# A change to a kernel

A Trainium2 kernel in raw Bass. Each change is traced through the code before it is run; then its result is given, and at the end why.

## The inputs

From the reference program:

~~~python
kernel_name = 'mk_perceiver_d1_seqx_r8_3adc09'
~~~

The reference program's inputs, by name, type and shape:

~~~text
x: float32 [128, 32, 128]
ctx_1024: float32 [128, 257, 128]
mask_Bx1xSxS2_bf0: bool [128, 1, 32, 257]
L0_xattn_wq_w: float32 [128, 128]
L0_xattn_wq_b: float32 [128]
L0_xattn_wk_w: float32 [128, 128]
L0_xattn_wk_b: float32 [128]
L0_xattn_wv_w: float32 [128, 128]
L0_xattn_wv_b: float32 [128]
L0_xattn_wo_w: float32 [128, 128]
L0_xattn_wo_b: float32 [128]
L0_xattn_ln_g: float32 [128]
L0_xattn_ln_b: float32 [128]
L0_attn_Wq: float32 [128, 128]
L0_attn_bq: float32 [128]
L0_attn_Wk: float32 [128, 128]
L0_attn_bk: float32 [128]
L0_attn_Wv: float32 [128, 128]
L0_attn_bv: float32 [128]
L0_attn_Wpos: float32 [128, 128]
L0_attn_Wout: float32 [128, 128]
L0_attn_bout: float32 [128]
L0_attn_u_bias: float32 [16, 8]
L0_attn_v_bias: float32 [16, 8]
L0_attn_ln_gamma: float32 [128]
L0_attn_ln_beta: float32 [128]
L0_ffn_router_w: float32 [128, 8]
L0_ffn_router_b: float32 [8]
L0_ffn_routed_w1: float32 [8, 128, 64]
L0_ffn_routed_w3: float32 [8, 128, 64]
L0_ffn_routed_w2: float32 [8, 64, 128]
L0_ffn_shared_w1: float32 [2, 128, 64]
L0_ffn_shared_w3: float32 [2, 128, 64]
L0_ffn_shared_w2: float32 [2, 64, 128]
~~~

## The kernel

This version passes the check below. Parts that the changes do not touch are left out, as marked.

~~~python
import math
import numpy as np
import concourse.bass as bass
from concourse import mybir
NB, S, D = 128, 32, 128
S2 = 257
ARENA = 13900
HEADS, HD = 16, 8
P = 128
BT = P // S
TILES = NB // BT
GT = 4
PR = 4
HG = P // S
POS = 2 * S - 1
EXPERTS, HID, SHARED = 8, 64, 2
FR, FS = EXPERTS * HID, SHARED * HID
FF = FR + FS
CHUNKS = FF // P
EPS = 1e-5
DK = float(np.float32(np.sqrt(np.float16(HD))) + np.float32(1e-8))
GW = D + 1
OW = 36
WEIGHT_BLOCKS = [
# ... lines 25 to 31 left out
ROW_BLOCKS = [("xbv", D), ("xbo", D), ("ln_g", D), ("ln_b", D), ("abv", D), ("abo", D), ("rb", EXPERTS)]
def offsets(blocks):
    at, out = 0, {}
    for name, n in blocks:
        out[name] = (at, n)
        at += n
    return out, at
WEIGHT_AT, WEIGHT_COLS = offsets(WEIGHT_BLOCKS)
ROW_AT, ROW_COLS = offsets(ROW_BLOCKS)
def perceiver_kernel(nc, x, ctx_main, ctx_last, mask, weights, rows, out, pos_scratch, v_scratch):
    f32 = mybir.dt.float32
    ALU = mybir.AluOpType
    ACT = mybir.ActivationFunctionType
    AX = mybir.AxisListType.X
    from contextlib import ExitStack
    ctx = ExitStack()
    with ctx:
        def sb(name, shape, dt=f32):
            return ctx.enter_context(nc.sbuf_tensor(name, shape, dt))
        def sem(name):
            return ctx.enter_context(nc.semaphore(name))
        w_sb = sb("w_sb", [P, WEIGHT_COLS])
        row_sb = sb("row_sb", [P, ROW_COLS])
        def W(name):
            at, n = WEIGHT_AT[name]
            return w_sb[:, at:at + n]
        def ROW(name):
            at, n = ROW_AT[name]
            return row_sb[:, at:at + n]
        x_all = sb("x_all", [P, TILES, D])
        q_all = sb("q_all", [P, NB, S])
        k_all = sb("k_all", [P, NB * S])
# ... lines 64 to 66 left out
        xbq_s, xbv_n, qu_b, qv_b = (cols[:, n:n + 1] for n in range(4))
        bk_heads = sb("bk_heads", [P, P])
        pos_blk = sb("pos_blk", [P, HEADS, POS])
        mask_sb = sb("mask_sb", [P, S * S2 // 4])
        pos_st = mask_sb[:, 0:PR * HEADS * S].rearrange("p (r n) -> p r n", r=PR)
        flag = sb("flag", [P, 2])
        flag_tile = sb("flag_tile", [P, TILES])
        k_blk = sb("k_blk", [P, 2, HEADS, GT * P])
        v_blk = sb("v_blk", [P, 2, BT, HG, OW])
        arena = sb("arena", [P, ARENA])
        def phase():
            at = [0]
            def part(name, shape):
                n = int(np.prod(shape[1:]))
                assert at[0] + n <= ARENA, name
                flat = arena[0:shape[0], at[0]:at[0] + n]
                at[0] += n
                names = [f"d{k}" for k in range(len(shape) - 1)]
                if len(names) == 1:
                    return flat
                return flat.rearrange(f"p ({' '.join(names)}) -> p {' '.join(names)}", **dict(zip(names[1:], shape[2:])))
            return part
# ... lines 89 to 117 left out
        xn = cross_part("xn", [P, 2, D])
        xnt = cross_part("xnt", [P, 2, P])
        v_st = cross_part("v_st", [P, 2, D])
        qv = sb("qv", [P, 2, NB])
        pos_sb = attend_part("pos_sb", [P, 2, GT, HEADS * S])
        v_rep = attend_part("v_rep", [P, 2, GT * BT, D])
        qu = attend_part("qu", [P, 2, P])
        sc = attend_part("sc", [P, 2, HEADS * S])
        mx = attend_part("mx", [P, 2, HEADS])
        z_sb = attend_part("z_sb", [P, 2, HEADS * S])
        e_sb = attend_part("e_sb", [P, 2, HEADS * S])
        et = attend_part("et", [P, 2, HG, P])
        rden = attend_part("rden", [P, 2, HG, HG])
        cn = attend_part("cn", [P, 2, D])
        cnt = attend_part("cnt", [P, 2, P])
# ... lines 133 to 152 left out
        bank = [ctx.enter_context(nc.psum_tensor(f"bank{n}", [P, 512], f32)) for n in range(8)]
# ... lines 154 to 171 left out
        v_stored = [sem("v_stored0"), sem("v_stored1")]
        qv_done, p_ps, p_done = sem("qv_done"), sem("p_ps"), sem("p_done")
        pos_stored = [sem(f"pos_stored{r}") for r in range(PR)]
        pos_in = [sem("pos_in0"), sem("pos_in1")]
        vrep_in = [sem("vrep_in0"), sem("vrep_in1")]
        kblk_in = [sem("kblk_in0"), sem("kblk_in1")]
        vblk_done, xb_done, qu_done, s_ps, sc_done, mx_done, z_done, e_done = (
            sem(n) for n in ("vblk_done", "xb_done", "qu_done", "s_ps", "sc_done", "mx_done", "z_done", "e_done"))
        et_ps, et_done, o_ps, rden_done, cn_done, cnt_ps, cnt_done, a_ps, x_att = (
            sem(n) for n in ("et_ps", "et_done", "o_ps", "rden_done", "cn_done", "cnt_ps", "cnt_done", "a_ps", "x_att"))
# ... lines 182 to 190 left out
        out_tok = out.rearrange("(t b) s d -> t (b s) d", b=BT)
        def at(buf, t):
            return buf[:, bass.ds(t, 1), :].rearrange("p o n -> p (o n)")
        def dram_at(ap, t):
            return ap[bass.ds(t, 1)].rearrange("o p n -> (o p) n")
        def pipeline(eng, step, depth, unroll=2):
            peel = -(-depth // unroll) * unroll
            for i in range(peel):
                step(i, i % unroll, lambda k, i=i: i >= k)
            with eng.Fori(0, (TILES - peel) // unroll) as turn:
                for n in range(unroll):
                    step(unroll * turn + (peel + n), n, lambda k: True)
            for i in range(TILES, TILES + depth):
                step(i, i % unroll, lambda k, i=i: i - k < TILES)
        def rounds(eng, body, total, ring=2):
            for slot in range(ring):
                body(slot, slot, True)
            with eng.Fori(0, total // ring - 1) as turn:
                for slot in range(ring):
                    body(ring * turn + (ring + slot), slot, False)
        def loads_in(t, slot, n, ring=2):
            return t * (16 // ring * n) + (16 * n - 16 // ring * n * slot)
        def group_in(t, m, n):
            return (t - m) * (2 * n) + 16 * n
        def cap(count):
            return min(count, TILES) if isinstance(count, int) else count
        def is_step(i, n):
            return isinstance(i, int) and i == n
        block = ctx.enter_context(nc.Block())
        @block.sync
        def _(sp):
            sp.dma_start(x_all[:], x_tok).then_inc(x_in, 16)
            sp.dma_start(w_sb[:], weights).then_inc(weights_in, 16)
            sp.dma_start(row_sb[:], rows.partition_broadcast(P)).then_inc(weights_in, 16)
            def load_context(i, slot, on):
                if on(0):
                    if on(2):
                        sp.wait_ge(g_ps, 2 * i - 2)
                    sp.dma_start(c_sb[:, slot, :, :, 0:D], ctx_main[bass.ds(i, 1)].rearrange("o p b c d -> (o p) b c d")).then_inc(ctx_in[slot], 16)
                    sp.dma_start(cl_sb[:, slot, :, 0:D], ctx_last[bass.ds(i, 1)]).then_inc(ctx_in[slot], 16)
                if is_step(i, 1):
                    sp.dma_start(mask_sb[:].bitcast(mybir.dt.uint8), mask).then_inc(mask_in, 16)
                if on(8):
                    sp.wait_ge(v_done, i - 7)
                    sp.dma_start(dram_at(v_scratch, i - 8), v_st[:, slot, :]).then_inc(v_stored[slot], 16)
            sp.wait_ge(ones_set, 1)
            sp.wait_ge(last_ones_set, 1)
            pipeline(sp, load_context, 8)
            pos_tok = pos_scratch.rearrange("(t b) i n -> t (b i) n", b=BT)
            v_tok = v_scratch.rearrange("t (b j) d -> j (t b) d", b=BT)
            def store_position(i, slot):
                sp.wait_ge(p_done, i + 3)
                sp.dma_start(pos_scratch[:, bass.ds(i, 1), :].rearrange("b o n -> b (o n)"), pos_st[:, slot, :]).then_inc(pos_stored[slot], 16)
            def load_keys(g, slot, h):
                sp.dma_start(k_blk[HD * h:HD * h + HD, slot, h, :],
                             k_all[HD * h:HD * h + HD, bass.ds(g * (GT * P), GT * P)]).then_inc(kblk_in[slot], 16)
            def load_values(g, slot):
                for h in range(HG):
                    sp.dma_start(v_rep[S * h:S * h + S, slot, :, :], v_tok[:, bass.ds(g * (GT * BT), GT * BT), :]).then_inc(vrep_in[slot], 16)
            with sp.Fori(0, S // 2 // PR) as turn:
                for slot in range(PR):
                    store_position(PR * turn + slot, slot)
            sp.wait_ge(k_done, TILES)
            sp.wait_ge(zeros_set, 1)
            for i in range(S // 2, S):
                store_position(i, i % PR)
                load_keys(0, 0, i - S // 2)
            for s in range(2):
                sp.wait_ge(v_stored[s], 16 * TILES // 2)
            load_values(0, 0)
            for s in range(PR):
                sp.wait_ge(pos_stored[s], 16 * S // PR)
            sp.wait_ge(zeros_set, 2)
            def load_group(g, slot, first):
                if not first:
                    sp.wait_ge(sc_done, GT * g - GT)
                sp.dma_start(pos_sb[:, slot, :, :], pos_tok[bass.ds(g * GT, GT)].rearrange("t p n -> p t n")).then_inc(pos_in[slot], 16)
                if is_step(g, 0):
                    return
                if not first:
                    sp.wait_ge(s_ps, GT * g - GT)
                for h in range(HEADS):
                    load_keys(g, slot, h)
                if not first:
                    sp.wait_ge(vblk_done, GT * g - GT)
                load_values(g, slot)
            rounds(sp, load_group, TILES // GT)
            with sp.Fori(0, TILES // 2) as pair:
                for slot in range(2):
                    t = 2 * pair + slot
                    sp.wait_ge(x_out, t + 1)
                    sp.dma_start(dram_at(out_tok, t), at(x_all, t)).then_inc(out_stored[slot], 16)
            for s in range(2):
                sp.wait_ge(out_stored[s], 16 * TILES // 2)
        @block.gpsimd
        def _(pool):
# ... lines 287 to 292 left out
            def cross(i, slot, on):
# ... lines 294 to 297 left out
                if on(1):
                    pool.wait_ge(x1_done, i)
                    pool.tensor_tensor(at(x1b, i - 1), x1[:, other, :], ROW("xbo"), ALU.add).then_inc(x1b_done, 1)
                if on(4):
                    pool.wait_ge(ven_done, i - 3)
# ... lines 303 to 306 left out
                if on(5):
                    pool.wait_ge(yn_done, i - 4)
                    pool.tensor_tensor(fin[:, other, :], yn[:, other, :], ROW("ln_g"), ALU.mult).then_inc(fin_mul, 1)
                    pool.wait_ge(fin_mul, i - 4)
                    pool.tensor_tensor(fin2[:, other, :], fin[:, other, :], ROW("ln_b"), ALU.add).then_inc(fin_add, 1)
                    pool.wait_ge(fin_add, i - 4)
                    pool.tensor_tensor(at(x_all, i - 5), at(x_all, i - 5), fin2[:, other, :], ALU.add).then_inc(x_new, 1)
            pipeline(pool, cross, 6)
            for s in range(2):
                pool.memset(k_blk[:, s], 0.0).then_inc(zeros_set, 1)
            pool.wait_ge(ct_done, TILES)
            for s in range(2):
                pool.tensor_copy(v_blk[:, s, :, :, 32:OW].rearrange("p b g o -> p (b g) o"),
                                 W("ones4").unsqueeze(1).broadcast_to([P, BT * HG, 4])).then_inc(zeros_set, 1)
            pool.wait_ge(x_new, TILES)
            pool.wait_ge(xn_done, TILES)
            def spread(t, n, on):
                slot, group, r = n % 2, n // GT, n % GT
                if r == 0:
                    pool.wait_ge(vrep_in[group], group_in(t, n, HG))
                if on(2):
                    pool.wait_ge(o_ps, t - 1)
                pool.tensor_tensor(v_blk[:, slot, :, :, 0:32], v_rep[:, group, BT * r:BT * r + BT, :].rearrange("p b (g n) -> p b g n", g=HG),
                                   W("vmask").unsqueeze(1).unsqueeze(1).broadcast_to([P, BT, HG, 32]), ALU.mult).then_inc(vblk_done, 1)
                pool.tensor_tensor(at(x_all, t), at(x_all, t), ROW("abo"), ALU.add).then_inc(xb_done, 1)
            for t in range(2 * GT):
                spread(t, t, lambda k, t=t: t >= k)
            with pool.Fori(0, TILES // (2 * GT) - 1) as turn:
                for n in range(2 * GT):
                    spread(2 * GT * turn + (2 * GT + n), n, lambda k: True)
            def gate(i, slot, on):
                if on(0):
                    pool.wait_ge(ve3_done, i + 1)
                    pool.tensor_tensor(rs3[:, slot:slot + 1], ve3[:, slot:slot + 1], half[:], ALU.pow).then_inc(rs3_done, 1)
                if on(2):
                    pool.wait_ge(sg_done, i - 1)
                    pool.wait_ge(gates_done, i - 1)
                    pool.tensor_tensor(sgg[:, slot, :].rearrange("p (e n) -> p e n", e=EXPERTS), sg[:, slot, 0:FR].rearrange("p (e n) -> p e n", e=EXPERTS),
                                       gates[:, slot, :].unsqueeze(2).broadcast_to([P, EXPERTS, HID]), ALU.mult).then_inc(sgg_done, 1)
            pipeline(pool, gate, 2)
        @block.scalar
        def _(act):
            act.wait_ge(weights_in, 32)
            act.wait_ge(cols_set, 4)
            def cross(i, slot, on):
                if on(0):
                    act.wait_ge(xt_ps, i + 1)
                    act.activation(x1t[:, slot, :], bank[0][:, 0:P], ACT.Copy).then_inc(xt_done, 1)
                    if on(2):
                        act.wait_ge(vs_ps, i - 1)
                    act.wait_ge(g_ps, 2 * i + 1)
                    act.activation(g_sb[:, slot, 0:2, :], bank[2][:, 0:2 * GW].rearrange("p (b n) -> p b n", b=2), ACT.Copy).then_inc(g_done, 1)
                    if on(2):
                        act.wait_ge(c_ps, i - 1)
                    act.wait_ge(qt_ps, i + 1)
                    act.activation(qt[:, slot, :], bank[0][:, P:2 * P], ACT.Identity, bias=xbq_s, scale=1.0 / DK).then_inc(qt_done, 1)
                if on(5):
                    s = (slot + 1) % 2
# ... lines 365 to 367 left out
                    act.wait_ge(xnt_ps, i - 4)
                    act.activation(xnt[:, s, :], bank[7][:, 0:P], ACT.Identity, bias=W("beta"), scale=W("gamma")).then_inc(xnt_done, 1)
                if on(0):
                    act.wait_ge(g_ps, 2 * i + 2)
                    act.activation(g_sb[:, slot, 2:4, :], bank[3][:, 0:2 * GW].rearrange("p (b n) -> p b n", b=2), ACT.Copy).then_inc(g_done, 1)
                if on(5):
                    act.wait_ge(qk_ps, i - 4)
                    act.activation(q_all[:, bass.ds((i - 5) * BT, BT), :].rearrange("p b s -> p (b s)"), bank[7][:, P:2 * P], ACT.Copy).then_inc(q_done, 1)
                    act.activation(k_all[:, bass.ds((i - 5) * P, P)], bank[7][:, 2 * P:3 * P], ACT.Identity, bias=W("abk")).then_inc(k_done, 1)
            pipeline(act, cross, 7)
            act.wait_ge(q_done, TILES)
            with act.Fori(0, S // 2) as pair:
                for slot in range(2):
                    i = 2 * pair + slot
                    act.wait_ge(p_ps, i + 1)
                    act.activation(qv[:, slot, :], q_all[:, :, bass.ds(i, 1)].rearrange("p b o -> p (b o)"), ACT.Identity, bias=qv_b).then_inc(qv_done, 1)
            def attend(i, n, on):
                slot = n % 2
                if on(0):
                    if on(2):
                        act.wait_ge(s_ps, i - 1)
                    act.activation(qu[:, slot, :], q_all[:, bass.ds(i * BT, BT), :].rearrange("p b s -> p (b s)"), ACT.Identity, bias=qu_b).then_inc(qu_done, 1)
                if on(2):
                    act.wait_ge(z_done, i - 1)
                    if on(4):
                        act.wait_ge(et_ps, i - 3)
                    act.activation(e_sb[:, slot, :], z_sb[:, slot, :], ACT.Exp, scale=1.0 / math.sqrt(HD)).then_inc(e_done, 1)
                    act.wait_ge(et_ps, i - 1)
                    if on(4):
                        act.wait_ge(o_ps, i - 3)
                    act.activation(et[:, slot, :, :].rearrange("p g n -> p (g n)"), bank[2 + slot][:, :], ACT.Copy).then_inc(et_done, 1)
                if on(3):
                    s = (slot + 1) % 2
                    act.wait_ge(cnt_ps, i - 2)
                    if on(5):
                        act.wait_ge(a_ps, i - 4)
                    act.activation(cnt[:, s, :], bank[5][:, 0:P], ACT.Copy).then_inc(cnt_done, 1)
            pipeline(act, attend, 5)
            def feed(i, slot, on):
                if on(0):
                    act.wait_ge(x3t_ps, i + 1)
                    if on(2):
                        act.wait_ge(ffb_ps, i - 1)
                    act.activation(x3t[:, slot, :], bank[6][:, 0:P], ACT.Copy).then_inc(x3t_done, 1)
                if on(2):
                    act.wait_ge(ht_ps, i - 1)
                    if on(4):
                        act.wait_ge(f_ps, i - 3)
                    act.activation(ht[:, slot, 512:FF], bank[2 + 2 * slot][:, 2 * FS:3 * FS], ACT.Copy)
                    act.activation(ht[:, slot, 0:512], bank[3][:, :], ACT.Copy).then_inc(ht_done, 1)
                if on(0):
                    act.wait_ge(dz_done, i + 1)
                    act.activation(th[:, slot:slot + 1], dz[:, slot:slot + 1], ACT.Tanh, scale=0.5).then_inc(th_done, 1)
                    if on(2):
                        act.wait_ge(h_done, i - 1)
                        act.wait_ge(sgg_done, i - 1)
                    act.wait_ge(ab_ps, i + 1)
                    act.activation(sg[:, slot, 0:FR], bank[0][:, :], ACT.Silu)
                    act.wait_ge(ffb_ps, i + 1)
                    act.activation(sg[:, slot, FR:FF], bank[2 + 2 * slot][:, 0:FS], ACT.Silu).then_inc(sg_done, 1)
            pipeline(act, feed, 4)
        @block.vector
        def _(dve):
# ... lines 431 to 441 left out
            def moments(slot, src, stat, mv, ve, st_sem, mv_sem, ve_sem, count, scale, eps):
                dve.bn_stats(stat[:, slot, :], src).then_inc(st_sem, 1)
                dve.wait_ge(st_sem, count)
                dve.nop(nofuse=True)
                dve.bn_aggr(mv[:, slot, :], stat[:, slot, :]).then_inc(mv_sem, 1)
                dve.wait_ge(mv_sem, count)
                dve.tensor_scalar(ve[:, slot:slot + 1], mv[:, slot, 1:2], scale, eps, ALU.mult, ALU.add).then_inc(ve_sem, 1)
            def mask_flags():
                dve.wait_ge(mask_in, 16)
                dve.tensor_reduce(flag[:, 0:1], mask_sb[:].bitcast(mybir.dt.int32), AX, ALU.max).then_inc(flag_set, 1)
                dve.wait_ge(flag_set, 1)
                dve.tensor_scalar(flag[:, 1:2], flag[:, 0:1], 0.0, None, ALU.is_gt).then_inc(flag_set, 1)
                dve.wait_ge(flag_set, 2)
                dve.tensor_scalar(flag_tile[:], W("batch_tile"), flag[:, 1:2], None, ALU.mult).then_inc(ftile_set, 1)
            def mask_poison():
                dve.wait_ge(poison_sum, 1)
                dve.tensor_scalar(poison[:], bank[6][:, 0:TILES], -3.0e38, 3.0e38, ALU.mult, ALU.mult).then_inc(poison_set, 1)
                dve.wait_ge(poison_set, 1)
            def cross(i, slot, on):
# ... lines 461 to 490 left out
                if on(7):
                    dve.wait_ge(v_ps, i - 6)
                    if on(9):
                        dve.wait_ge(v_stored[other], loads_in(i - 9, other, 1))
                    dve.tensor_tensor(v_st[:, other, :], bank[6][:, P:2 * P], ROW("abv"), ALU.add).then_inc(v_done, 1)
                if on(2):
                    dve.wait_ge(t_ps, i - 1)
                    for b in range(BT):
                        dve.scalar_tensor_tensor(t_sb[:, slot, b, :], ROW("xbv"), g_sb[:, slot, b, D:GW],
                                                 bank[4][:, b * D:(b + 1) * D], ALU.mult, ALU.add).then_inc(t_done, 1)
                if on(3):
                    dve.wait_ge(c_ps, i - 2)
                    dve.wait_ge(rv_done, i - 2)
                    dve.tensor_tensor(ct_sb[:, other, :], bank[5][:, P:2 * P], rv_sb[:, other, :], ALU.add).then_inc(ct_done, 1)
                if on(2):
                    dve.wait_ge(vs_ps, i - 1)
                    dve.tensor_scalar(vs_sb[:, slot, :], bank[1][:, P:P + BT], xbv_n, None, ALU.add).then_inc(vs_done, 1)
                if on(4):
                    if on(6):
                        dve.wait_ge(fin_mul, i - 5)
                    dve.wait_ge(rsn_done, i - 3)
                    dve.tensor_scalar(yn[:, slot, :], y_sb[:, slot, :], mvn[:, slot, 0:1], rsn[:, slot:slot + 1], ALU.subtract, ALU.mult).then_inc(yn_done, 1)
                if on(2):
                    dve.wait_ge(vs_done, i - 1)
                    dve.wait_ge(r_ps, i - 1)
                    dve.tensor_tensor(rv_sb[:, slot, :].rearrange("p (b s) -> p b s", b=BT), bank[1][:, 0:P].rearrange("p (b s) -> p b s", b=BT),
                                      vs_sb[:, slot, :].unsqueeze(2).broadcast_to([P, BT, S]), ALU.mult).then_inc(rv_done, 1)
                if is_step(i, 2):
                    mask_flags()
            pipeline(dve, cross, 9)
            dve.sem_inc(p_done, 2)
            def keep_positions(i, slot, first):
                dve.wait_ge(p_ps, i + 3)
                if not first:
                    dve.wait_ge(pos_stored[slot], loads_in(i - PR, slot, 1, PR))
                dve.tensor_copy(pos_st[:, slot, :], bank[slot % 2][:, :]).then_inc(p_done, 1)
            rounds(dve, keep_positions, S, PR)
            def heads(ap):
                return ap.rearrange("p (h j) -> p h j", h=HEADS)
            def attend(i, n, on):
                slot, other = n % 2, (n + 1) % 2
                if on(0):
                    dve.wait_ge(s_ps, i + 1)
                    if n % GT == 0:
                        dve.wait_ge(pos_in[n // GT], group_in(i, n, 1))
                    dve.tensor_tensor(sc[:, slot, :], bank[slot][:, :], pos_sb[:, n // GT, n % GT, :], ALU.add).then_inc(sc_done, 1)
                if on(2):
                    dve.wait_ge(o_ps, i - 1)
                    dve.reciprocal(rden[:, slot, :, :], bank[4][:, 0:HG * OW].rearrange("p (g n) -> p g n", g=HG)[:, :, 32:OW]).then_inc(rden_done, 1)
                if on(0):
                    dve.wait_ge(sc_done, i + 1)
                    dve.tensor_reduce(mx[:, slot, :], heads(sc[:, slot, :]), AX, ALU.max).then_inc(mx_done, 1)
                if on(2):
                    dve.wait_ge(rden_done, i - 1)
                    if on(4):
                        dve.wait_ge(cnt_ps, i - 3)
                    dve.tensor_tensor(cn[:, slot, :].rearrange("p (g h n) -> p g h n", g=HG, h=HG),
                                      bank[4][:, 0:HG * OW].rearrange("p (g n) -> p g n", g=HG)[:, :, 0:32].rearrange("p g (h n) -> p g h n", h=HG),
                                      rden[:, slot, :, :].unsqueeze(3).broadcast_to([P, HG, HG, HD]), ALU.mult).then_inc(cn_done, 1)
                if on(0):
                    dve.wait_ge(mx_done, i + 1)
                    if on(2):
                        dve.wait_ge(e_done, i - 1)
                    dve.tensor_tensor(heads(z_sb[:, slot, :]), heads(sc[:, slot, :]),
                                      mx[:, slot, :].unsqueeze(2).broadcast_to([P, HEADS, S]), ALU.subtract).then_inc(z_done, 1)
                if on(3):
                    dve.wait_ge(a_ps, i - 2)
                    dve.wait_ge(xb_done, i - 2)
                    dve.tensor_tensor(at(x_all, i - 3), bank[6][:, 0:D], at(x_all, i - 3), ALU.add).then_inc(x_att, 1)
            pipeline(dve, attend, 4, 2 * GT)
            def feed(i, slot, on):
                other = (slot + 1) % 2
                L = lg[:, slot, :]
                mine = L.unsqueeze(2).broadcast_to([P, EXPERTS, EXPERTS])
                theirs = L.unsqueeze(1).broadcast_to([P, EXPERTS, EXPERTS])
                if on(5):
                    dve.wait_ge(f_ps, i - 4)
                    dve.tensor_tensor(at(x_all, i - 5), bank[5][:, 0:D], at(x_all, i - 5), ALU.add).then_inc(x_out, 1)
                if on(1):
                    if on(3):
                        dve.wait_ge(x3t_ps, i - 2)
                    dve.wait_ge(rs3_done, i)
                    dve.tensor_scalar(x3[:, other, :], at(x_all, i - 1), mv3[:, other, 0:1], rs3[:, other:other + 1], ALU.subtract, ALU.mult).then_inc(x3_done, 1)
                if on(2):
                    dve.wait_ge(lg_ps, i - 1)
                    dve.tensor_tensor(L, bank[6][:, P:P + EXPERTS], ROW("rb"), ALU.add).then_inc(lg_done, 1)
                if on(3):
                    if on(5):
# ... lines 579 to 581 left out
                if on(2):
                    dve.wait_ge(lg_done, i - 1)
                    dve.nop(nofuse=True)
                    dve.max(m8[:, slot, :], L).then_inc(m8_done, 1)
                    dve.tensor_tensor(cmp_eq[:, slot], theirs, mine, ALU.is_equal).then_inc(eq_done, 1)
                    dve.wait_ge(m8_done, i - 1)
# ... lines 588 to 627 left out
        def _(pe):
# ... lines 629 to 634 left out
            def cross(j, slot, on):
                other = (slot + 1) % 2
                def gram(half):
                    g = bank[2 + half]
                    for n in range(2):
                        b = 2 * half + n
                        o = g[:, n * GW:(n + 1) * GW]
                        mm(o, c_sb[:, slot, b, 0, 0:D], c_sb[:, slot, b, 0, :], start=True, stop=False)
                        mm(o, c_sb[:, slot, b, 1, 0:D], c_sb[:, slot, b, 1, :], start=False, stop=False)
                        last = mm(o, cl_sb[:, slot, b, 0:D], cl_sb[:, slot, b, :], start=False, stop=True)
                    last.then_inc(g_ps, 1)
# ... lines 646 to 674 left out
                if on(5):
# ... lines 676 to 679 left out
                    if on(6):
                        pe.wait_ge(v_done, j - 5)
                    mm(bank[6][:, P:2 * P], xnt[:, other, :], W("awv"), start=True, stop=True).then_inc(v_ps, 1)
                if on(1):
                    if on(2):
# ... lines 685 to 690 left out
                if on(0):
# ... lines 692 to 695 left out
                    last.then_inc(t_ps, 1)
                    mm(bank[1][:, P:P + BT], W("xwv"), g_sb[:, slot, :, D], start=True, stop=True).then_inc(vs_ps, 1)
                if on(1):
                    pe.wait_ge(m_done, j)
# ... lines 700 to 703 left out
                            last = mm(bank[5][r, P + S * b:P + S * b + S], m_sb[r, other, b, :], qt[r, other, S * b:S * b + S], start=True, stop=True)
                    last.then_inc(c_ps, 1)
            pipeline(pe, cross, 5)
            pe.sem_inc(p_ps, 2)
            pe.wait_ge(ct_done, TILES)
            with pe.Fori(0, S // 2) as pair:
                for slot in range(2):
                    i = 2 * pair + slot
                    pe.wait_ge(qv_done, i + 1)
                    pe.wait_ge(p_done, i + 1)
                    pe.nop(nofuse=True)
                    mm(bank[slot][:, :].rearrange("p (h j) -> p h j", h=HEADS), qv[:, slot, :], pos_blk[:, :, bass.ds((S - 1 - slot) - 2 * pair, S)],
                       start=True, stop=True).then_inc(p_ps, 1)
            pe.wait_ge(p_done, S + 2)
            pe.wait_ge(v_done, TILES)
            def attend(j, n, on):
                slot, other = n % 2, (n + 1) % 2
                if on(0):
                    pe.wait_ge(qu_done, j + 1)
                    if n % GT == 0:
                        pe.wait_ge(kblk_in[n // GT], group_in(j, n, HEADS))
                    if on(2):
                        pe.wait_ge(sc_done, j - 1)
                    for b in range(BT):
                        last = mm(bank[slot][S * b:S * b + S, :].rearrange("p (h j) -> p h j", h=HEADS), qu[:, slot, S * b:S * b + S],
                                  k_blk[:, n // GT, :, P * (n % GT) + S * b:P * (n % GT) + S * b + S], start=True, stop=True)
                    last.then_inc(s_ps, 1)
                if on(2):
                    pe.wait_ge(et_done, j - 1)
                    pe.wait_ge(vblk_done, j - 1)
                    if on(3):
                        pe.wait_ge(cn_done, j - 2)
                    for g in range(HG):
                        for b in range(BT):
                            last = mm(bank[4][S * b:S * b + S, g * OW:(g + 1) * OW], et[:, slot, g, S * b:S * b + S],
                                      v_blk[:, slot, b, g, :], start=True, stop=True)
                    last.then_inc(o_ps, 1)
                if on(1):
                    pe.wait_ge(e_done, j)
                    if on(3):
                        pe.wait_ge(et_done, j - 2)
                    for g in range(HG):
                        last = nc.tensor.transpose(bank[2 + other][:, g * P:(g + 1) * P], e_sb[:, other, g * P:(g + 1) * P], ident)
                    last.then_inc(et_ps, 1)
                if on(2):
                    pe.wait_ge(cn_done, j - 1)
                    if on(3):
                        pe.wait_ge(cnt_done, j - 2)
                    nc.tensor.transpose(bank[5][:, 0:P], cn[:, slot, :], ident).then_inc(cnt_ps, 1)
                if on(3):
                    pe.wait_ge(cnt_done, j - 2)
                    if on(4):
                        pe.wait_ge(x_att, j - 3)
                    mm(bank[6][:, 0:D], cnt[:, other, :], W("awo"), start=True, stop=True).then_inc(a_ps, 1)
            pipeline(pe, attend, 3, 2 * GT)
            pe.wait_ge(x_att, TILES)
            def feed(j, slot, on):
                if on(0):
                    pe.wait_ge(x3_done, j + 1)
                    if on(1):
                        pe.wait_ge(lg_done, j)
                    nc.tensor.transpose(bank[6][:, 0:P], x3[:, slot, :], ident).then_inc(x3t_ps, 1)
                if on(2):
                    pe.wait_ge(h_done, j - 1)
                    if on(3):
                        pe.wait_ge(ht_done, j - 2)
                    for c in range(CHUNKS):
                        o = bank[3][:, c * P:(c + 1) * P] if c < 4 else bank[2 + 2 * slot][:, 2 * FS:3 * FS]
                        last = nc.tensor.transpose(o, hh[:, slot, c * P:(c + 1) * P], ident)
                    last.then_inc(ht_ps, 1)
                if on(0):
                    pe.wait_ge(x3t_done, j + 1)
                    mm(bank[6][:, P:P + EXPERTS], x3t[:, slot, :], W("router"), start=True, stop=True).then_inc(lg_ps, 1)
                    if on(1):
                        pe.wait_ge(sg_done, j)
                    mm(bank[0][:, :], x3t[:, slot, :], W("w1")[:, 0:FR], start=True, stop=True).then_inc(ab_ps, 1)
                    mm(bank[1 + 6 * slot][:, :], x3t[:, slot, :], W("w3")[:, 0:FR], start=True, stop=True)
                    if on(2):
                        pe.wait_ge(ht_done, j - 1)
                    mm(bank[2 + 2 * slot][:, 0:FS], x3t[:, slot, :], W("w1")[:, FR:FF], start=True, stop=True)
                    mm(bank[2 + 2 * slot][:, FS:2 * FS], x3t[:, slot, :], W("w3")[:, FR:FF], start=True, stop=True).then_inc(ffb_ps, 1)
                if on(2):
                    pe.wait_ge(ht_done, j - 1)
                    if on(3):
                        pe.wait_ge(x_out, j - 2)
                    for c in range(CHUNKS):
                        last = mm(bank[5][:, 0:D], ht[:, slot, c * P:(c + 1) * P], W("w2")[:, c * D:(c + 1) * D],
                                  start=(c == 0), stop=(c == CHUNKS - 1))
                    last.then_inc(f_ps, 1)
            pipeline(pe, feed, 2)
def position_table():
    pos = np.arange(S, dtype=np.float32)[:, None]
    div = np.exp(np.arange(0, D, 2, dtype=np.float32) * np.float32(-math.log(10000.0) / D)).astype(np.float32)
    ang = pos * div
    plus = np.stack([np.sin(ang), np.cos(ang)], axis=-1).reshape(S, D)
    minus = np.stack([np.sin(-ang), np.cos(-ang)], axis=-1).reshape(S, D)
    return np.concatenate([plus[::-1], minus[1:]], axis=0).astype(np.float32)
# ... lines 801 to 816 left out
def kernel(**inputs):
# ... lines 818 to 820 left out
    X, A, F = "L0_xattn_", "L0_attn_", "L0_ffn_"
    def experts(name):
        return np.concatenate([a[F + "routed_" + name].transpose(1, 0, 2).reshape(D, FR),
                               a[F + "shared_" + name].transpose(1, 0, 2).reshape(D, FS)], axis=1)
# ... lines 825 to 847 left out
    args = [nc.dram_tensor(n, v.shape, mybir.dt.from_np(v.dtype), kind="ExternalInput").ap() for n, v in arrays.items()]
    out = nc.dram_tensor("out_x", (NB, S, D), f32, kind="ExternalOutput").ap()
    pos_scratch = nc.dram_tensor("pos_scratch", (NB, S, HEADS * S), f32, kind="Internal").ap()
    v_scratch = nc.dram_tensor("v_scratch", (TILES, P, D), f32, kind="Internal").ap()
    perceiver_kernel(nc, *args, out, pos_scratch, v_scratch)
    r = run_bass_kernel_spmd(nc, [arrays], core_ids=[0])
    return r.results[0]["out_x"]
~~~

## The check

Each version is built for the chip and then run in the instruction-level simulator with its race detector on. The run must end, and the outputs must be finite and agree with the reference within bounds. A version can fail by a data race, a semaphore race, a deadlock, NaN or inf, wrong values, a read of memory that it has not written, or a refusal by the build. The simulator fills memory that was never written with NaN and refuses most reads of bytes that still belong to an earlier tile. The race detector takes semaphore waits and drains, with what follows from them, as order. Queue order serves between TensorE's matmuls and transposes, except in the row-tile case below; on another engine it does not order a compute instruction's write after an earlier compute instruction's read, whatever the distance. It also counts as data races, when nothing orders them, two engines on one PSUM bank and 32-partition quadrant, reads included; two matmuls from different row tiles of one tiling mode into one bank and quadrant; and two Pool instructions in which different Q7 cores both read or both write the same 16 partitions, the cores being counted from each operand's start partition. A wait on an engine's compute instruction covers its earlier compute instructions. Most reads of SBUF or PSUM bytes last written under another tensor's name are refused, padding included.

## Change 1, to the kernel above

~~~diff
--- before.py
+++ after.py
@@ -118,7 +118,7 @@
         xn = cross_part("xn", [P, 2, D])
         xnt = cross_part("xnt", [P, 2, P])
         v_st = cross_part("v_st", [P, 2, D])
-        qv = sb("qv", [P, 2, NB])
+        qv = sb("qv", [P, PR, NB])
         pos_sb = attend_part("pos_sb", [P, 2, GT, HEADS * S])
         v_rep = attend_part("v_rep", [P, 2, GT * BT, D])
         qu = attend_part("qu", [P, 2, P])
@@ -216,6 +216,9 @@
             return min(count, TILES) if isinstance(count, int) else count
         def is_step(i, n):
             return isinstance(i, int) and i == n
+        def load_keys(eng, g, slot, h):
+            eng.dma_start(k_blk[HD * h:HD * h + HD, slot, h, :],
+                          k_all[HD * h:HD * h + HD, bass.ds(g * (GT * P), GT * P)]).then_inc(kblk_in[slot], 16)
         block = ctx.enter_context(nc.Block())
         @block.sync
         def _(sp):
@@ -237,40 +240,39 @@
             sp.wait_ge(last_ones_set, 1)
             pipeline(sp, load_context, 8)
             pos_tok = pos_scratch.rearrange("(t b) i n -> t (b i) n", b=BT)
-            v_tok = v_scratch.rearrange("t (b j) d -> j (t b) d", b=BT)
+            v_tok = v_scratch.rearrange("t (b j) d -> j (t b) d", b=BT).unsqueeze(0)
             def store_position(i, slot):
-                sp.wait_ge(p_done, i + 3)
+                sp.wait_ge(p_done, i + 1 + PR)
                 sp.dma_start(pos_scratch[:, bass.ds(i, 1), :].rearrange("b o n -> b (o n)"), pos_st[:, slot, :]).then_inc(pos_stored[slot], 16)
-            def load_keys(g, slot, h):
-                sp.dma_start(k_blk[HD * h:HD * h + HD, slot, h, :],
-                             k_all[HD * h:HD * h + HD, bass.ds(g * (GT * P), GT * P)]).then_inc(kblk_in[slot], 16)
             def load_values(g, slot):
-                for h in range(HG):
-                    sp.dma_start(v_rep[S * h:S * h + S, slot, :, :], v_tok[:, bass.ds(g * (GT * BT), GT * BT), :]).then_inc(vrep_in[slot], 16)
+                sp.dma_start(v_rep[:, slot, :, :].rearrange("(h j) b d -> h j b d", h=HG),
+                             v_tok[:, :, bass.ds(g * (GT * BT), GT * BT), :].broadcast_to([HG, S, GT * BT, D])).then_inc(vrep_in[slot], 16)
             with sp.Fori(0, S // 2 // PR) as turn:
                 for slot in range(PR):
                     store_position(PR * turn + slot, slot)
             sp.wait_ge(k_done, TILES)
             sp.wait_ge(zeros_set, 1)
-            for i in range(S // 2, S):
-                store_position(i, i % PR)
-                load_keys(0, 0, i - S // 2)
             for s in range(2):
                 sp.wait_ge(v_stored[s], 16 * TILES // 2)
             load_values(0, 0)
+            for i in range(S // 2, S):
+                store_position(i, i % PR)
+                load_keys(sp, 0, 0, i - S // 2)
             for s in range(PR):
                 sp.wait_ge(pos_stored[s], 16 * S // PR)
             sp.wait_ge(zeros_set, 2)
             def load_group(g, slot, first):
                 if not first:
                     sp.wait_ge(sc_done, GT * g - GT)
+                if is_step(g, 0):
+                    for t in range(GT):
+                        sp.dma_start(pos_sb[:, slot, t, :], pos_tok[t]).then_inc(pos_in[slot], 16)
+                    return
                 sp.dma_start(pos_sb[:, slot, :, :], pos_tok[bass.ds(g * GT, GT)].rearrange("t p n -> p t n")).then_inc(pos_in[slot], 16)
-                if is_step(g, 0):
-                    return
                 if not first:
                     sp.wait_ge(s_ps, GT * g - GT)
-                for h in range(HEADS):
-                    load_keys(g, slot, h)
+                for h in range(HEADS if is_step(g, 1) else HEADS - GT):
+                    load_keys(sp, g, slot, h)
                 if not first:
                     sp.wait_ge(vblk_done, GT * g - GT)
                 load_values(g, slot)
@@ -323,17 +325,32 @@
             def spread(t, n, on):
                 slot, group, r = n % 2, n // GT, n % GT
                 if r == 0:
-                    pool.wait_ge(vrep_in[group], group_in(t, n, HG))
+                    pool.wait_ge(vrep_in[group], group_in(t, n, 1))
                 if on(2):
                     pool.wait_ge(o_ps, t - 1)
                 pool.tensor_tensor(v_blk[:, slot, :, :, 0:32], v_rep[:, group, BT * r:BT * r + BT, :].rearrange("p b (g n) -> p b g n", g=HG),
                                    W("vmask").unsqueeze(1).unsqueeze(1).broadcast_to([P, BT, HG, 32]), ALU.mult).then_inc(vblk_done, 1)
                 pool.tensor_tensor(at(x_all, t), at(x_all, t), ROW("abo"), ALU.add).then_inc(xb_done, 1)
+            def load_ahead(t, n):
+                slot = (n // GT + 1) % 2
+                if n % GT == 0:
+                    pool.wait_ge(s_ps, t)
+                load_keys(pool, (t - n % GT) // GT + 1 if isinstance(t, int) else turn_group + n // GT + 1, slot, HEADS - GT + n % GT)
             for t in range(2 * GT):
                 spread(t, t, lambda k, t=t: t >= k)
-            with pool.Fori(0, TILES // (2 * GT) - 1) as turn:
+                if t >= GT:
+                    load_ahead(t, t)
+            with pool.Fori(1, TILES // (2 * GT) - 1) as turn:
+                turn_group = 2 * turn
                 for n in range(2 * GT):
-                    spread(2 * GT * turn + (2 * GT + n), n, lambda k: True)
+                    t = 2 * GT * turn + n
+                    spread(t, n, lambda k: True)
+                    load_ahead(t, n)
+            for n in range(2 * GT):
+                t = TILES - 2 * GT + n
+                spread(t, n, lambda k: True)
+                if n < GT:
+                    load_ahead(t, n)
             def gate(i, slot, on):
                 if on(0):
                     pool.wait_ge(ve3_done, i + 1)
@@ -376,33 +393,33 @@
                     act.activation(k_all[:, bass.ds((i - 5) * P, P)], bank[7][:, 2 * P:3 * P], ACT.Identity, bias=W("abk")).then_inc(k_done, 1)
             pipeline(act, cross, 7)
             act.wait_ge(q_done, TILES)
-            with act.Fori(0, S // 2) as pair:
-                for slot in range(2):
-                    i = 2 * pair + slot
+            with act.Fori(0, S // PR) as turn:
+                for slot in range(PR):
+                    i = PR * turn + slot
                     act.wait_ge(p_ps, i + 1)
                     act.activation(qv[:, slot, :], q_all[:, :, bass.ds(i, 1)].rearrange("p b o -> p (b o)"), ACT.Identity, bias=qv_b).then_inc(qv_done, 1)
             def attend(i, n, on):
-                slot = n % 2
-                if on(0):
-                    if on(2):
-                        act.wait_ge(s_ps, i - 1)
-                    act.activation(qu[:, slot, :], q_all[:, bass.ds(i * BT, BT), :].rearrange("p b s -> p (b s)"), ACT.Identity, bias=qu_b).then_inc(qu_done, 1)
+                slot, other = n % 2, (n + 1) % 2
+                if on(3):
+                    act.wait_ge(et_ps, i - 2)
+                    if on(5):
+                        act.wait_ge(o_ps, i - 4)
+                    act.activation(et[:, other, :, :].rearrange("p g n -> p (g n)"), bank[2 + other][:, :], ACT.Copy).then_inc(et_done, 1)
                 if on(2):
                     act.wait_ge(z_done, i - 1)
                     if on(4):
                         act.wait_ge(et_ps, i - 3)
                     act.activation(e_sb[:, slot, :], z_sb[:, slot, :], ACT.Exp, scale=1.0 / math.sqrt(HD)).then_inc(e_done, 1)
-                    act.wait_ge(et_ps, i - 1)
-                    if on(4):
-                        act.wait_ge(o_ps, i - 3)
-                    act.activation(et[:, slot, :, :].rearrange("p g n -> p (g n)"), bank[2 + slot][:, :], ACT.Copy).then_inc(et_done, 1)
-                if on(3):
-                    s = (slot + 1) % 2
-                    act.wait_ge(cnt_ps, i - 2)
-                    if on(5):
-                        act.wait_ge(a_ps, i - 4)
-                    act.activation(cnt[:, s, :], bank[5][:, 0:P], ACT.Copy).then_inc(cnt_done, 1)
-            pipeline(act, attend, 5)
+                if on(4):
+                    act.wait_ge(cnt_ps, i - 3)
+                    if on(6):
+                        act.wait_ge(a_ps, i - 5)
+                    act.activation(cnt[:, slot, :], bank[5][:, 0:P], ACT.Copy).then_inc(cnt_done, 1)
+                if on(0):
+                    if on(2):
+                        act.wait_ge(s_ps, i - 1)
+                    act.activation(qu[:, slot, :], q_all[:, bass.ds(i * BT, BT), :].rearrange("p b s -> p (b s)"), ACT.Identity, bias=qu_b).then_inc(qu_done, 1)
+            pipeline(act, attend, 6)
             def feed(i, slot, on):
                 if on(0):
                     act.wait_ge(x3t_ps, i + 1)
@@ -518,12 +535,12 @@
                 if is_step(i, 2):
                     mask_flags()
             pipeline(dve, cross, 9)
-            dve.sem_inc(p_done, 2)
+            dve.sem_inc(p_done, PR)
             def keep_positions(i, slot, first):
-                dve.wait_ge(p_ps, i + 3)
+                dve.wait_ge(p_ps, i + 1 + PR)
                 if not first:
                     dve.wait_ge(pos_stored[slot], loads_in(i - PR, slot, 1, PR))
-                dve.tensor_copy(pos_st[:, slot, :], bank[slot % 2][:, :]).then_inc(p_done, 1)
+                dve.tensor_copy(pos_st[:, slot, :], bank[slot][:, :]).then_inc(p_done, 1)
             rounds(dve, keep_positions, S, PR)
             def heads(ap):
                 return ap.rearrange("p (h j) -> p h j", h=HEADS)
@@ -531,15 +548,27 @@
                 slot, other = n % 2, (n + 1) % 2
                 if on(0):
                     dve.wait_ge(s_ps, i + 1)
-                    if n % GT == 0:
-                        dve.wait_ge(pos_in[n // GT], group_in(i, n, 1))
+                    if isinstance(i, int) and i < GT:
+                        dve.wait_ge(pos_in[0], 16 * i + 16)
+                    elif n % GT == 0:
+                        dve.wait_ge(pos_in[n // GT], group_in(i, n, 1) + (16 * (GT - 1) if n < GT else 0))
                     dve.tensor_tensor(sc[:, slot, :], bank[slot][:, :], pos_sb[:, n // GT, n % GT, :], ALU.add).then_inc(sc_done, 1)
+                if on(4):
+                    dve.wait_ge(a_ps, i - 3)
+                    dve.wait_ge(xb_done, i - 3)
+                    dve.tensor_tensor(at(x_all, i - 4), bank[6][:, 0:D], at(x_all, i - 4), ALU.add).then_inc(x_att, 1)
+                if on(0):
+                    dve.wait_ge(sc_done, i + 1)
+                    dve.tensor_reduce(mx[:, slot, :], heads(sc[:, slot, :]), AX, ALU.max).then_inc(mx_done, 1)
                 if on(2):
                     dve.wait_ge(o_ps, i - 1)
                     dve.reciprocal(rden[:, slot, :, :], bank[4][:, 0:HG * OW].rearrange("p (g n) -> p g n", g=HG)[:, :, 32:OW]).then_inc(rden_done, 1)
                 if on(0):
-                    dve.wait_ge(sc_done, i + 1)
-                    dve.tensor_reduce(mx[:, slot, :], heads(sc[:, slot, :]), AX, ALU.max).then_inc(mx_done, 1)
+                    dve.wait_ge(mx_done, i + 1)
+                    if on(2):
+                        dve.wait_ge(e_done, i - 1)
+                    dve.tensor_tensor(heads(z_sb[:, slot, :]), heads(sc[:, slot, :]),
+                                      mx[:, slot, :].unsqueeze(2).broadcast_to([P, HEADS, S]), ALU.subtract).then_inc(z_done, 1)
                 if on(2):
                     dve.wait_ge(rden_done, i - 1)
                     if on(4):
@@ -547,16 +576,6 @@
                     dve.tensor_tensor(cn[:, slot, :].rearrange("p (g h n) -> p g h n", g=HG, h=HG),
                                       bank[4][:, 0:HG * OW].rearrange("p (g n) -> p g n", g=HG)[:, :, 0:32].rearrange("p g (h n) -> p g h n", h=HG),
                                       rden[:, slot, :, :].unsqueeze(3).broadcast_to([P, HG, HG, HD]), ALU.mult).then_inc(cn_done, 1)
-                if on(0):
-                    dve.wait_ge(mx_done, i + 1)
-                    if on(2):
-                        dve.wait_ge(e_done, i - 1)
-                    dve.tensor_tensor(heads(z_sb[:, slot, :]), heads(sc[:, slot, :]),
-                                      mx[:, slot, :].unsqueeze(2).broadcast_to([P, HEADS, S]), ALU.subtract).then_inc(z_done, 1)
-                if on(3):
-                    dve.wait_ge(a_ps, i - 2)
-                    dve.wait_ge(xb_done, i - 2)
-                    dve.tensor_tensor(at(x_all, i - 3), bank[6][:, 0:D], at(x_all, i - 3), ALU.add).then_inc(x_att, 1)
             pipeline(dve, attend, 4, 2 * GT)
             def feed(i, slot, on):
                 other = (slot + 1) % 2
@@ -704,17 +723,17 @@
                             last = mm(bank[5][r, P + S * b:P + S * b + S], m_sb[r, other, b, :], qt[r, other, S * b:S * b + S], start=True, stop=True)
                     last.then_inc(c_ps, 1)
             pipeline(pe, cross, 5)
-            pe.sem_inc(p_ps, 2)
+            pe.sem_inc(p_ps, PR)
             pe.wait_ge(ct_done, TILES)
-            with pe.Fori(0, S // 2) as pair:
-                for slot in range(2):
-                    i = 2 * pair + slot
+            with pe.Fori(0, S // PR) as turn:
+                for slot in range(PR):
+                    i = PR * turn + slot
                     pe.wait_ge(qv_done, i + 1)
                     pe.wait_ge(p_done, i + 1)
                     pe.nop(nofuse=True)
-                    mm(bank[slot][:, :].rearrange("p (h j) -> p h j", h=HEADS), qv[:, slot, :], pos_blk[:, :, bass.ds((S - 1 - slot) - 2 * pair, S)],
+                    mm(bank[slot][:, :].rearrange("p (h j) -> p h j", h=HEADS), qv[:, slot, :], pos_blk[:, :, bass.ds((S - 1 - slot) - PR * turn, S)],
                        start=True, stop=True).then_inc(p_ps, 1)
-            pe.wait_ge(p_done, S + 2)
+            pe.wait_ge(p_done, S + PR)
             pe.wait_ge(v_done, TILES)
             def attend(j, n, on):
                 slot, other = n % 2, (n + 1) % 2
@@ -728,6 +747,11 @@
                         last = mm(bank[slot][S * b:S * b + S, :].rearrange("p (h j) -> p h j", h=HEADS), qu[:, slot, S * b:S * b + S],
                                   k_blk[:, n // GT, :, P * (n % GT) + S * b:P * (n % GT) + S * b + S], start=True, stop=True)
                     last.then_inc(s_ps, 1)
+                if on(3):
+                    pe.wait_ge(cn_done, j - 2)
+                    if on(4):
+                        pe.wait_ge(cnt_done, j - 3)
+                    nc.tensor.transpose(bank[5][:, 0:P], cn[:, other, :], ident).then_inc(cnt_ps, 1)
                 if on(2):
                     pe.wait_ge(et_done, j - 1)
                     pe.wait_ge(vblk_done, j - 1)
@@ -738,6 +762,11 @@
                             last = mm(bank[4][S * b:S * b + S, g * OW:(g + 1) * OW], et[:, slot, g, S * b:S * b + S],
                                       v_blk[:, slot, b, g, :], start=True, stop=True)
                     last.then_inc(o_ps, 1)
+                if on(3):
+                    pe.wait_ge(cnt_done, j - 2)
+                    if on(4):
+                        pe.wait_ge(x_att, j - 3)
+                    mm(bank[6][:, 0:D], cnt[:, other, :], W("awo"), start=True, stop=True).then_inc(a_ps, 1)
                 if on(1):
                     pe.wait_ge(e_done, j)
                     if on(3):
@@ -745,16 +774,6 @@
                     for g in range(HG):
                         last = nc.tensor.transpose(bank[2 + other][:, g * P:(g + 1) * P], e_sb[:, other, g * P:(g + 1) * P], ident)
                     last.then_inc(et_ps, 1)
-                if on(2):
-                    pe.wait_ge(cn_done, j - 1)
-                    if on(3):
-                        pe.wait_ge(cnt_done, j - 2)
-                    nc.tensor.transpose(bank[5][:, 0:P], cn[:, slot, :], ident).then_inc(cnt_ps, 1)
-                if on(3):
-                    pe.wait_ge(cnt_done, j - 2)
-                    if on(4):
-                        pe.wait_ge(x_att, j - 3)
-                    mm(bank[6][:, 0:D], cnt[:, other, :], W("awo"), start=True, stop=True).then_inc(a_ps, 1)
             pipeline(pe, attend, 3, 2 * GT)
             pe.wait_ge(x_att, TILES)
             def feed(j, slot, on):
~~~

### Trace

1. The hunks, in order.
   - `qv` grows from 2 to `PR` = 4 slots, 1 KiB more per partition.
   - `load_keys` moves out and takes an engine.
   - SP: `store_position` waits on `i + 1 + PR`. `load_values` becomes one four-dim DMA, issued earlier. Group 0 of `pos_sb` loads by four DMAs on `pos_in[0]`. From group 2, SP loads 12 heads.
   - Pool: `vrep_in` count drops to one DMA per group. `load_ahead` loads heads 12 to 15, and the loop is split into peel, `Fori(1, ...)` and tail.
   - ACT: `qv` ring 4; `attend` is reordered, `et` lags 3, `cnt` lags 4, depth 6.
   - DVE: `p_done` seed 4, `bank[slot]` for four slots, new `pos_in` waits, `x_att` lags 4, reordering.
   - PE: `p_ps` seed 4, banks 0 to 3 for positions, the `cnt` transpose lags 3, reordering.

2. Position ring. TILES = 32, S = 32. PE at i waits `p_done >= i + 1`; with seed 4, i = 0..3 pass on the seed and i = 4 needs 5, which is copy 0, the previous reader of bank 0. DVE waits `p_ps >= i + 5`, matmul i. ACT at i = 4 waits `p_ps >= 5`, matmul 0, before rewriting `qv[:, 0]`. SP waits `p_done >= i + 5`, copy i. At i = 31 these are 32, 36, 32 and 36; PE finally waits `S + PR` = 36. The slice start `S - 1 - slot - PR * turn` ends at 0.

3. Are banks 2 and 3 free for the new position matmuls? ACT reads them into `g_sb` in `cross`. PE waits on `qv_done`, whose first increment follows ACT's whole `cross` pipeline, so those reads are covered. DVE's `cross` is partly left out; its printed reads use banks 1, 4, 5 and 6.

4. Is `v_rep` written over live arena bytes by the earlier `load_values(0, 0)`? SP has seen `p_done` for the first 16 copies, which follow DVE's `cross`, and ACT's and PE's through the position chain. It also waits on both `v_stored`. Pool's `cross` ends in `x_new`; the lines that make `xn` are left out, so that link is not settled here.

5. The new destination `v_rep[:, slot, :, :].rearrange("(h j) b d -> h j b d", h=HG)` has h stepping 32 partitions and j stepping one. The Trainium skill (DMA: Bandwidth & Descriptors) warns that a non-leading SBUF dim stepping whole partitions mis-addresses on the chip, since only dim 0 gives the partition. The source has step 0 on h. Whether lowering or the simulator reads it flat cannot be told from the code; it stays a risk. Read flat, h·32 + j receives source row j, exactly what the four old DMAs wrote. `vrep_in` counts: t = 0 wants 16, t = 8 wants 2·8 + 16 = 32, t = 24 wants 64, one DMA per use of each slot.

6. Key loads. Pool at t = 4..7 loads group 2, slot 0, heads 12..15. The loop has turn 1 and 2: t = 8..11 load group 3, t = 12..15 group 4, t = 16..23 groups 5 and 6. The tail t = 24..27 loads group 7, slot 1. SP loads all 16 heads of groups 0 and 1. Each group thus gets 16 DMAs, and PE waits 256 for k = 0, 512 for the next use.
   - Can a later group's increments meet an earlier wait? Pool waits `s_ps >= t` at t = 4, which is all of group 0; PE had to pass the 256 wait first. SP's `s_ps` wait gives the same.
   - Is `k_all` ready for Pool? `s_ps >= 4` follows `kblk_in`, whose DMAs follow SP's `k_done` wait.
   - Can Pool block PE? `spread(7)` needs `o_ps >= 6`, reached at PE step 7, before step 8 needs group 2.

7. The reordered attention. At PE step j, the transpose of tile j-3 needs `cn_done >= j - 2`, done in DVE step j-1, and `cnt_done >= j - 3`, ACT step j. The output of tile j-2 needs `et_done >= j - 1`, the first act of ACT step j+1, which needs `et_ps >= j - 1` from PE step j-1. The projection needs `cnt_done >= j - 2`, also in ACT step j+1, needing `z_done >= j` from DVE step j-1 and the `cnt_ps` just issued. DVE's `x_att` at step j needs `a_ps >= j - 3` from PE step j-1. No cycle shows. Slots agree: `et[:, other]` for i-3, `cnt[:, slot]` for i-4, `cn[:, other]` for j-3. In the tail, tile 31 is finished at PE step 34 and at ACT and DVE step 35, all within their depths.

8. `pos_in[0]`. SP issues, with no wait between them:
   `for t in range(GT): sp.dma_start(pos_sb[:, slot, t, :], pos_tok[t]).then_inc(pos_in[slot], 16)`.
   All four add to one semaphore, up to 64. DVE waits `pos_in[0], 16 * i + 16`: 16, 32, 48, 64 for i = 0..3. Does 16 mean that tile 0 has landed? Each transfer raises the count as its own engines finish. The Trainium skill (DMA: Bandwidth & Descriptors) says that completion is not FIFO per issuing engine and that two DMAs in flight on one semaphore can fill each other's count before the first has landed.

9. Does anything hold back DMA 1 until DVE passes the wait for DMA 0? The `t` loop has no wait, and the `pos_stored` waits before it concern `pos_scratch` only. So 15 increments of DMA 0 and one of DMA 1 satisfy the wait for 16. The other printed DMA waits differ: `kblk_in`, `weights_in` and the final `v_stored` count everything outstanding, and the ring waits on `v_stored` and `pos_stored` keep one store per slot in flight. Only the fourth wait, 64, is unambiguous.

10. Later `pos_in` values agree: at i = 8, `group_in` gives 32, plus 48 makes 80 = 64 + 16. Group 2's load waits `sc_done >= 4`, so it cannot feed the early waits. The ambiguity is confined to i = 0..2.

11. Forecast. The rings, key counts and attention order hold. The fault expected first is the trio of waits on `pos_in[0]` at 16, 32 and 48, which increments of different unordered DMAs can meet on any schedule the detector considers: a semaphore race. The same hole leaves DVE's reads of `pos_sb` unordered, but the wait itself is the likelier report. The split-partition `v_rep` DMA comes earlier in the program but its handling is uncertain, so it ranks second.

Verdict before the run: it fails with a semaphore race (chance of passing: 17 in 100).

### Result

The version was refused by the build.

~~~text
AssertionError: Cannot rearrange SBTensorHandle or PSumTensorHandle across different partitions
  line 871, in kernel: perceiver_kernel(nc, *args, out, pos_scratch, v_scratch)
  line 223, in perceiver_kernel: @block.sync
  line 257, in _: load_values(0, 0)
  line 248, in load_values: sp.dma_start(v_rep[:, slot, :, :].rearrange("(h j) b d -> h j b d", h=HG),
~~~

## Trying a fix

The build stops in `load_values(0, 0)`, before any simulation. `v_rep[:, slot, :, :]` has 128 partitions, and `"(h j) b d -> h j b d"` splits dim 0, leaving the partition in two dims, which the assertion refuses. Step 5 doubted this line but expected it to build. A direct source cannot merge h and j either, since h has step 0. The repair has to supply four transfers, one per partition range, with the plain `v_tok` view and a Pool count of `HG` DMAs per group; the earlier issue point stays. No other printed rearrange splits SBUF partitions. The refusal also hides the fault of steps 8 and 9: increments of unordered `pos_in[0]` transfers can meet the waits for 16, 32 and 48. One semaphore per first-group transfer keeps DVE's tile-by-tile start.

~~~diff
--- before.py
+++ after.py
@@ -174,4 +174,5 @@
         pos_stored = [sem(f"pos_stored{r}") for r in range(PR)]
         pos_in = [sem("pos_in0"), sem("pos_in1")]
+        pos_first = [sem(f"pos_first{t}") for t in range(GT)]
         vrep_in = [sem("vrep_in0"), sem("vrep_in1")]
         kblk_in = [sem("kblk_in0"), sem("kblk_in1")]
@@ -241,11 +242,11 @@
             pipeline(sp, load_context, 8)
             pos_tok = pos_scratch.rearrange("(t b) i n -> t (b i) n", b=BT)
-            v_tok = v_scratch.rearrange("t (b j) d -> j (t b) d", b=BT).unsqueeze(0)
+            v_tok = v_scratch.rearrange("t (b j) d -> j (t b) d", b=BT)
             def store_position(i, slot):
                 sp.wait_ge(p_done, i + 1 + PR)
                 sp.dma_start(pos_scratch[:, bass.ds(i, 1), :].rearrange("b o n -> b (o n)"), pos_st[:, slot, :]).then_inc(pos_stored[slot], 16)
             def load_values(g, slot):
-                sp.dma_start(v_rep[:, slot, :, :].rearrange("(h j) b d -> h j b d", h=HG),
-                             v_tok[:, :, bass.ds(g * (GT * BT), GT * BT), :].broadcast_to([HG, S, GT * BT, D])).then_inc(vrep_in[slot], 16)
+                for h in range(HG):
+                    sp.dma_start(v_rep[S * h:S * h + S, slot, :, :], v_tok[:, bass.ds(g * (GT * BT), GT * BT), :]).then_inc(vrep_in[slot], 16)
             with sp.Fori(0, S // 2 // PR) as turn:
                 for slot in range(PR):
@@ -267,5 +268,5 @@
                 if is_step(g, 0):
                     for t in range(GT):
-                        sp.dma_start(pos_sb[:, slot, t, :], pos_tok[t]).then_inc(pos_in[slot], 16)
+                        sp.dma_start(pos_sb[:, slot, t, :], pos_tok[t]).then_inc(pos_first[t], 16)
                     return
                 sp.dma_start(pos_sb[:, slot, :, :], pos_tok[bass.ds(g * GT, GT)].rearrange("t p n -> p t n")).then_inc(pos_in[slot], 16)
@@ -326,5 +327,5 @@
                 slot, group, r = n % 2, n // GT, n % GT
                 if r == 0:
-                    pool.wait_ge(vrep_in[group], group_in(t, n, 1))
+                    pool.wait_ge(vrep_in[group], group_in(t, n, HG))
                 if on(2):
                     pool.wait_ge(o_ps, t - 1)
@@ -550,7 +551,7 @@
                     dve.wait_ge(s_ps, i + 1)
                     if isinstance(i, int) and i < GT:
-                        dve.wait_ge(pos_in[0], 16 * i + 16)
+                        dve.wait_ge(pos_first[i], 16)
                     elif n % GT == 0:
-                        dve.wait_ge(pos_in[n // GT], group_in(i, n, 1) + (16 * (GT - 1) if n < GT else 0))
+                        dve.wait_ge(pos_in[n // GT], group_in(i, n, 1) - (16 if n < GT else 0))
                     dve.tensor_tensor(sc[:, slot, :], bank[slot][:, :], pos_sb[:, n // GT, n % GT, :], ALU.add).then_inc(sc_done, 1)
                 if on(4):
~~~

The value loads return to a form that built before, with waits of 64 for each slot's first group and 128 for its second. Each early position wait now counts one transfer only. `pos_in[0]` starts with group 2, so tile 8 waits for 16 and tile 16 for 32. Four more semaphores must fit. Remaining risks are Pool and SP adding to the same `kblk_in`, and left-out readers of banks 2 and 3; passing is more likely than not. Chance of passing: 70 in 100.

The patched version stopped with an error in the simulator.

~~~text
RuntimeError: Attempt to update semaphore #178 kblk_in0 in software dma but it must start at 0 and instead its value is 336
~~~

### A second try, on top of the first

The first patch built and simulation began, so the refusal is gone and another fault that it hid now shows. The message names `kblk_in0`: a software DMA's semaphore must start at 0, and it holds 336. SP adds 16 · 16 = 256 for group 0 and, at that moment, 5 · 16 = 80 for group 2. `load_ahead` then issues Pool's first transfer into it. `load_keys(pool, ...)` set this off; `kblk_in[1]` has the same slip. Pool needs semaphores of its own, first used at 0, and PE must wait on both sources. For use k of a slot, SP supplies 256 + 192k, which is `group_in(j, n, HEADS - GT) + 16 * GT`; Pool supplies 64k, which is `group_in(j, n, GT) - 16 * GT`, from tile 8. Pool's early key loads stay.

~~~diff
--- before.py
+++ after.py
@@ -177,4 +177,5 @@
         vrep_in = [sem("vrep_in0"), sem("vrep_in1")]
         kblk_in = [sem("kblk_in0"), sem("kblk_in1")]
+        kblk_pool = [sem("kblk_pool0"), sem("kblk_pool1")]
         vblk_done, xb_done, qu_done, s_ps, sc_done, mx_done, z_done, e_done = (
             sem(n) for n in ("vblk_done", "xb_done", "qu_done", "s_ps", "sc_done", "mx_done", "z_done", "e_done"))
@@ -218,7 +219,7 @@
         def is_step(i, n):
             return isinstance(i, int) and i == n
-        def load_keys(eng, g, slot, h):
+        def load_keys(eng, g, slot, h, loaded=kblk_in):
             eng.dma_start(k_blk[HD * h:HD * h + HD, slot, h, :],
-                          k_all[HD * h:HD * h + HD, bass.ds(g * (GT * P), GT * P)]).then_inc(kblk_in[slot], 16)
+                          k_all[HD * h:HD * h + HD, bass.ds(g * (GT * P), GT * P)]).then_inc(loaded[slot], 16)
         block = ctx.enter_context(nc.Block())
         @block.sync
@@ -337,5 +338,5 @@
                 if n % GT == 0:
                     pool.wait_ge(s_ps, t)
-                load_keys(pool, (t - n % GT) // GT + 1 if isinstance(t, int) else turn_group + n // GT + 1, slot, HEADS - GT + n % GT)
+                load_keys(pool, (t - n % GT) // GT + 1 if isinstance(t, int) else turn_group + n // GT + 1, slot, HEADS - GT + n % GT, kblk_pool)
             for t in range(2 * GT):
                 spread(t, t, lambda k, t=t: t >= k)
@@ -742,5 +743,7 @@
                     pe.wait_ge(qu_done, j + 1)
                     if n % GT == 0:
-                        pe.wait_ge(kblk_in[n // GT], group_in(j, n, HEADS))
+                        pe.wait_ge(kblk_in[n // GT], group_in(j, n, HEADS - GT) + 16 * GT)
+                        if on(2 * GT):
+                            pe.wait_ge(kblk_pool[n // GT], group_in(j, n, GT) - 16 * GT)
                     if on(2):
                         pe.wait_ge(sc_done, j - 1)
~~~

Pool's semaphores are touched by Pool alone and start at 0. PE waits 256, 448, 640 and 832 on SP's counts, and 64, 128 and 192 on Pool's from tile 8. Each wait covers all transfers outstanding on its semaphore, and the next group's follow `s_ps`. Both waits precede the same matmul, so key data stays ordered. Two more semaphores must fit; the later reordered attention remains untested. Chance of passing: 76 in 100.

The patched version passed the check.

The check's pass confirms the patched version, which was not run on a chip. The patch cures both refusals and keeps Pool's early key loads, but gives up the single `load_values` DMA. "The repair has to supply four transfers" is too strong: the message refuses the split view, not one transfer over 128 partitions. The `pos_first` hunk was never tested alone, so the race on `pos_in[0]` is unproven by any run.

## Why change 1 failed

The rule for the first fault comes from the assertion: an SBUF or PSUM handle may not be rearranged across partitions. Before the change, `v_rep[S * h:S * h + S, slot, :, :]` kept dim 0 whole, one slice per DMA. The stop comes while SP's program is traced, so no wait was examined and the mis-addressing that step 5 feared was never reached.

The second fault has its own rule. The Trainium skill (DMA: Bandwidth & Descriptors) asks for a dedicated DMA semaphore that is 0 at its first DMA use, and the simulator enforces this on a software DMA. A DMA from SP is hardware-generated and one from Pool is software-generated. Before the change SP alone loaded keys, so no software DMA met SP's count. Step 6 counted 16 DMAs per group rightly and named the engine that issues each, but did not ask whether Pool's may add to a semaphore that SP has already raised.

On a chip. The build refuses this version, so no program exists and nothing reaches a chip.

The trace in hindsight. Step 5 stood at the right line and did not close it. It assumed that the view would exist: "Whether lowering or the simulator reads it flat cannot be told from the code". Only mis-addressing was weighed, not refusal of the view. The printed code gave a hint: the other printed SBUF and PSUM rearranges keep the partition dim whole, and splits such as `"(t b) i n -> t (b i) n"` are applied to DRAM tensors.

Step 11 then ranked a semaphore race above it. A refusal at build comes before anything the simulator reports, so the doubtful operand had to be settled first.

Step 6 asked whether the key loads add up and whether they are ordered. It left open whether the semaphore suits both issuing engines: Pool's first DMA on it finds SP's count there.

The race of steps 8 and 9, three waits on `pos_in[0]` below 64 with four loads in flight, follows from the printed lines: the later loads are ordered neither after those waits nor after the increments they count. No run reported it, because the build stopped first and both tries already carried `pos_first`.

To carry over. When a change merges several partition-sliced DMAs into one, check that the SBUF side keeps its partition dim whole through every `rearrange`: this builder refused a view that split it. When a change moves some DMAs to Pool, give them a semaphore of their own that is still 0 at their first use. Settle such operand questions before ranking any race, since the build comes first.
